# Start-up rescheduling of the GNN layer: weight-load semaphores split by consumer, third early group's layer norm and the residual load moved later

A Trainium2 kernel in raw Bass, reviewed for correctness before it was run.

## The reference

~~~python
import numpy as np
import jax
import jax.numpy as jnp
def _softmax(x, axis=-1):
    return jax.nn.softmax(x, axis=axis)
def _gelu(x):
    return jax.nn.gelu(x, approximate=True)
def _silu(x):
    return jax.nn.silu(x)
def _sigmoid(x):
    return jax.nn.sigmoid(x)
def _layernorm(x, axis=-1, eps=1e-05):
    m = jnp.mean(x, axis=axis, keepdims=True)
    v = jnp.var(x, axis=axis, keepdims=True)
    return (x - m) / jnp.sqrt(v + eps)
def _scatter_add(tgt, idx, src, axis=0):
    return tgt.at[idx].add(src)
def _segment_sum(src, seg, n):
    return jax.ops.segment_sum(src, seg, n)
kernel_name = 'mk_gnn_preln_d1_gnn_r8_38d407'
def setup_inputs(seed: int=0):
    np.random.seed(seed)
    _w = jnp.asarray
    def _rec_inputs():
        import jax
        import jax.numpy as jnp
        _gk = jax.random.key(seed)
        x = -0.0001006 + 1 * jax.random.normal(jax.random.fold_in(_gk, 1), (6250, 96), jnp.float32)
        _s = jax.random.randint(jax.random.fold_in(_gk, 2), (50000,), 0, 6250, jnp.int32)
        _d = jax.random.randint(jax.random.fold_in(_gk, 3), (50000,), 0, 6250, jnp.int32)
        _loop = jnp.arange(6250, dtype=jnp.int32)
        src = jnp.concatenate([_s, _d, _loop])
        dst = jnp.concatenate([_d, _s, _loop])
        _o = jnp.argsort(dst, stable=True)
        src = src[_o]
        dst = dst[_o]
        edge_attr_96 = 5.93493e-05 + 1.00006 * jax.random.normal(jax.random.fold_in(_gk, 11), (106250, 96), jnp.float32)
        return (x, src, dst, edge_attr_96)
    x, src, dst, edge_attr_96 = _rec_inputs()
    def _L0_gnn_setup():
        import jax, jax.numpy as jnp
        import numpy as np
        N_NODES = 6250
        N_EDGES = 100000
        NIN = 96
        NOUT = 96
        key = jax.random.key(seed)
        ks = jax.random.split(key, 10)
        s = 1.0 / np.sqrt(NIN)
        so = 1.0 / np.sqrt(NOUT)
        return {'x': jax.random.normal(ks[0], (N_NODES, NIN), dtype=jnp.float32), 'edge_index': jax.random.randint(ks[1], (2, N_EDGES), 0, N_NODES, dtype=jnp.int64), 'edge_attr': jax.random.normal(ks[2], (N_EDGES, NIN), dtype=jnp.float32), 'W_edge': jax.random.uniform(ks[3], (NIN, NIN), jnp.float32, -s, s), 'b_edge': jax.random.uniform(ks[4], (NIN,), jnp.float32, -s, s), 'eps': jnp.zeros((), dtype=jnp.float32), 'W1': jax.random.uniform(ks[5], (NOUT, NIN), jnp.float32, -s, s), 'b1': jax.random.uniform(ks[6], (NOUT,), jnp.float32, -s, s), 'W2': jax.random.uniform(ks[7], (NOUT, NOUT), jnp.float32, -so, so), 'b2': jax.random.uniform(ks[8], (NOUT,), jnp.float32, -so, so)}
    _L0_gnn_all = _L0_gnn_setup()
    _L0_gnn_in = {k: v for k, v in _L0_gnn_all.items() if k in ('W_edge', 'b_edge', 'eps', 'W1', 'b1', 'W2', 'b2')}
    del _L0_gnn_all
    return {'x': x, 'src': src, 'dst': dst, 'edge_attr_96': edge_attr_96, 'L0_gnn_W_edge': _L0_gnn_in['W_edge'], 'L0_gnn_b_edge': _L0_gnn_in['b_edge'], 'L0_gnn_eps': _L0_gnn_in['eps'], 'L0_gnn_W1': _L0_gnn_in['W1'], 'L0_gnn_b1': _L0_gnn_in['b1'], 'L0_gnn_W2': _L0_gnn_in['W2'], 'L0_gnn_b2': _L0_gnn_in['b2']}
def reference(x, src, dst, edge_attr_96, L0_gnn_W_edge, L0_gnn_b_edge, L0_gnn_eps, L0_gnn_W1, L0_gnn_b1, L0_gnn_W2, L0_gnn_b2):
    import jax
    import jax.numpy as jnp
    def _L0_gnn_ref(x, edge_index, edge_attr, W_edge, b_edge, eps, W1, b1, W2, b2):
        import jax, jax.numpy as jnp
        import numpy as np
        N_NODES = 6250
        N_EDGES = 100000
        NIN = 96
        NOUT = 96
        ea = edge_attr @ W_edge.T + b_edge
        src, dst = (edge_index[0], edge_index[1])
        msg = jax.nn.relu(x[src] + ea)
        aggr = jax.ops.segment_sum(msg, dst, num_segments=N_NODES)
        h = (1.0 + eps) * x + aggr
        h = jax.nn.relu(h @ W1.T + b1)
        return h @ W2.T + b2
    edge_index = jnp.stack([src, dst])
    h = jnp.maximum(_layernorm(x, axis=-1), 0.0)
    x = x + _L0_gnn_ref(h, edge_index, edge_attr_96, L0_gnn_W_edge, L0_gnn_b_edge, L0_gnn_eps, L0_gnn_W1, L0_gnn_b1, L0_gnn_W2, L0_gnn_b2)
    return x
_drawn_inputs = setup_inputs
def setup_inputs(seed=0):
    import zlib
    import numpy as np
    out = dict(_drawn_inputs(seed))
    spreads = {}
    factors = {'L0_gnn_b1': 6.168}
    for name, (base, spread) in spreads.items():
        noise = np.random.default_rng([zlib.crc32(name.encode()), seed]).standard_normal(out[name].shape)
        drawn = base * np.exp(spread * noise) if base else spread * noise
        out[name] = jnp.asarray(drawn.astype(out[name].dtype))
    for name, factor in factors.items():
        out[name] = (out[name] * factor).astype(out[name].dtype)
    return out
~~~

## The kernel before

This version passed the check below.

~~~python
from contextlib import ExitStack
import numpy as np
import concourse.bass as bass
from concourse import mybir
ALU = mybir.AluOpType
ACT = mybir.ActivationFunctionType
F32 = mybir.dt.float32
I32 = mybir.dt.int32
AX = mybir.AxisListType
EDGE_TILE = 128
GROUP_TILES = 10
HALF_TILES = 5
WINDOW = 128
BANK = 512
NODE_TILE = 128
CHUNK_TILES = 4
EARLY = 3
RING = 4
LN_EPS = 1e-5
def gnn_layer(nc, x, edge_blocks, edge_tail, src_blocks, dst_tiles, src_tail, dst_tail, dst_rows, w_edge_t, b_edge,
              eps, w1_t, b1, w2_t, b2, out):
    N, D = x.shape
    GROUPS, _, GE = edge_blocks.shape
    TAIL = edge_tail.shape[1]
    ROWS = GROUPS + 1
    ROUNDS = (GROUPS - EARLY) // RING
    HALF = HALF_TILES * D
    TILES = -(-N // NODE_TILE)
    CHUNK = CHUNK_TILES * NODE_TILE
    CHUNKS = N // CHUNK
    LAST = N - CHUNKS * CHUNK
    NODE_PARTS = next(p for p in range(128, 0, -1) if N % p == 0)
    NODE_COLS = N // NODE_PARTS
    CUT = max(1, NODE_COLS * 9 // 40)
    cuts = [(0, CUT), (CUT, 2 * CUT), (2 * CUT, 3 * CUT), (3 * CUT, NODE_COLS)]
    TURN = BANK // NODE_PARTS
    TURNS = -(-NODE_COLS // TURN)
    assert GE == GROUP_TILES * EDGE_TILE and 0 < TAIL <= EDGE_TILE
    assert GROUPS == EARLY + ROUNDS * RING and RING % 2 == 0 and HALF <= BANK and D % 32 == 0 and D < 128
    assert 0 < LAST <= NODE_TILE and CHUNK <= BANK and 2 * ROWS <= BANK
    def buffer_of(g):
        return (g - EARLY) % 2
    h_table = nc.dram_tensor("h_table", (N, D), F32, kind="Internal").ap()
    with ExitStack() as ctx:
        def sb(name, shape, dt=F32):
            return ctx.enter_context(nc.sbuf_tensor(name, shape, dt))
        def psum(name):
            return ctx.enter_context(nc.psum_tensor(name, [128, BANK], F32))
        def sem(name):
            return ctx.enter_context(nc.semaphore(name))
        x_nodes = sb("x_nodes", [NODE_PARTS, NODE_COLS * D])
        h_nodes = sb("h_nodes", [NODE_PARTS, NODE_COLS * D])
        result = sb("result", [128, (CHUNKS * CHUNK_TILES + 1) * D])
        early_rows = sb("early_rows", [128, EARLY * GROUP_TILES * D])
        early_src = sb("early_src", [128, EARLY, GROUP_TILES], I32)
        LN_COLS = NODE_COLS + EARLY * GROUP_TILES
        stats = sb("stats", [128, LN_COLS, 6])
        mean_twice = sb("mean_twice", [128, LN_COLS])
        mean_gap = sb("mean_gap", [128, LN_COLS])
        square_sum = sb("square_sum", [128, LN_COLS])
        gap_term = sb("gap_term", [128, LN_COLS])
        std = sb("std", [128, LN_COLS])
        rstd = sb("rstd", [128, LN_COLS])
        shift = sb("shift", [128, LN_COLS])
        eps_col = sb("eps_col", [128, 1])
        acc = sb("acc", [D, N + 2 * WINDOW])
        eps_in = sb("eps_in", [D, 1])
        one_eps = sb("one_eps", [D, 1])
        w_edge = sb("w_edge", [D + 1, D])
        w1 = sb("w1", [D, D])
        b1_col = sb("b1_col", [D, 1])
        w2 = sb("w2", [D + 1, D])
        ident = sb("ident", [128, 128])
        iota_sb = sb("iota_sb", [128, WINDOW])
        dst_by_row = sb("dst_by_row", [ROWS, GE], I32)
        first_last = sb("first_last", [ROWS, 2])
        bounds_f = sb("bounds_f", [128, 2 * ROWS])
        bounds_i = sb("bounds_i", [1, 2 * ROWS], I32)
        least_later = sb("least_later", [1, GROUPS])
        least_chunks = sb("least_chunks", [1, GROUPS])
        chunk_passed = sb("chunk_passed", [1, GROUPS, CHUNKS])
        chunks_free = sb("chunks_free", [1, GROUPS])
        limits = sb("limits", [1, GROUPS], I32)
        edge_in = [sb(f"edge_in{b}", [D + 1, GE]) for b in range(2)]
        src_in_sb = [sb(f"src{r}", [128, GROUP_TILES], I32) for r in range(RING)]
        dst_all = sb("dst_all", [128, GROUPS * GROUP_TILES], I32)
        gathered = [sb(f"gathered{r}", [128, GROUP_TILES * D]) for r in range(RING)]
        msg = [sb(f"msg{b}", [128, GROUP_TILES * D]) for b in range(2)]
        dst_rel = [sb(f"dst_rel{b}", [128, GROUP_TILES]) for b in range(2)]
        select = [sb(f"select{b}", [128, GROUP_TILES, WINDOW]) for b in range(2)]
        dst_rel_tail = sb("dst_rel_tail", [TAIL, 1])
        select_tail = sb("select_tail", [TAIL, 1, WINDOW])
        edge_tail_in = sb("edge_tail_in", [D + 1, TAIL])
        src_tail_in = sb("src_tail_in", [TAIL, 1], I32)
        dst_tail_in = sb("dst_tail_in", [TAIL, 1], I32)
        gathered_tail = sb("gathered_tail", [TAIL, D])
        msg_tail = sb("msg_tail", [TAIL, D])
        hidden = sb("hidden", [D + 1, CHUNK])
        edge_ps = [[psum(f"edge_ps{b}{i}") for i in range(2)] for b in range(2)]
        agg_ps = psum("agg_ps")
        iota_ps = psum("iota_ps")
        work_ps = [psum(f"work_ps{b}") for b in range(2)]
        early_src_in = sem("early_src_in")
        x_in = [sem(f"x_in{i}") for i in range(len(cuts))]
        result_in = sem("result_in")
        dst_in = sem("dst_in")
        dst_all_in = sem("dst_all_in")
        weights_in = sem("weights_in")
        tail_in = sem("tail_in")
        ident_made = sem("ident_made")
        iota_made = sem("iota_made")
        iota_copied = sem("iota_copied")
        ones_set = sem("ones_set")
        one_eps_set = sem("one_eps_set")
        dve_step = sem("dve_step")
        variance_done = sem("variance_done")
        std_done = sem("std_done")
        scales_done = sem("scales_done")
        early_done = sem("early_done")
        h_done = [sem(f"h_done{i}") for i in range(len(cuts))]
        table_stored = sem("table_stored")
        bounds_min_max = sem("bounds_min_max")
        bounds_spread = sem("bounds_spread")
        bounds_ready = sem("bounds_ready")
        h_turned = sem("h_turned")
        acc_ready = sem("acc_ready")
        edges_in = [sem(f"edges_in{b}") for b in range(2)]
        src_in = [sem(f"src_in{r}") for r in range(RING)]
        early_in = [[sem(f"early_in{g}{i}") for i in range(2)] for g in range(EARLY)]
        gather_in = [[sem(f"gather_in{r}{i}") for i in range(2)] for r in range(RING)]
        gather_cleared = sem("gather_cleared")
        tail_gather_in = sem("tail_gather_in")
        tail_edge_done = sem("tail_edge_done")
        tail_added = sem("tail_added")
        tail_relu_done = sem("tail_relu_done")
        edge_done = sem("edge_done")
        added = sem("added")
        relu_done = sem("relu_done")
        offsets_made = sem("offsets_made")
        select_made = sem("select_made")
        agg_done = sem("agg_done")
        acc_summed = sem("acc_summed")
        more_offsets_made = sem("more_offsets_made")
        more_select_made = sem("more_select_made")
        more_agg_done = sem("more_agg_done")
        more_acc_summed = sem("more_acc_summed")
        mlp1_done = sem("mlp1_done")
        mlp_relu_done = sem("mlp_relu_done")
        mlp2_done = sem("mlp2_done")
        result_done = sem("result_done")
        stored = sem("stored")
        N_WEIGHTS = 7
        N_TAIL = 3
        def in_cols(array, cut):
            return array.rearrange("(p j) d -> p j d", j=NODE_COLS)[:, cut[0]:cut[1], :]
        def in_tiles(buffer, j0, j1):
            return buffer[:, j0 * D:j1 * D].rearrange("p (j d) -> p j d", d=D)
        last_rows = slice(CHUNKS * CHUNK, N)
        last_cols = slice(CHUNKS * CHUNK_TILES * D, (CHUNKS * CHUNK_TILES + 1) * D)
        out_chunks = out[0:CHUNKS * CHUNK, :].rearrange("(c p k) d -> c p (k d)", k=CHUNK_TILES, p=NODE_TILE)
        x_chunks = x[0:CHUNKS * CHUNK, :].rearrange("(c p k) d -> p c (k d)", k=CHUNK_TILES, p=NODE_TILE)
        acc_nodes = acc[:, 0:N].rearrange("d (p j) -> d j p", j=NODE_COLS)
        def step_of(g):
            return g if isinstance(g, int) and g < EARLY else EARLY if isinstance(g, int) and g == GROUPS else g + 1
        def first_at(g):
            return bounds_i[0:1, bass.ds(ROWS - 1 - g, 1)]
        def last_at(g):
            return bounds_i[0:1, bass.ds(2 * ROWS - 1 - g, 1)]
        def load_bounds(eng, g):
            return (eng.value_load(first_at(g), min_val=0, max_val=N - 1),
                    eng.value_load(last_at(g), min_val=0, max_val=N - 1))
        def limit_at(g):
            return limits[0:1, bass.ds(GROUPS - 2 - g, 1)]
        def early_mlp(eng, next_chunk, limit, one_chunk):
            with eng.If_lt(next_chunk, limit):
                with eng.Fori(eng.snap(next_chunk), limit) as c:
                    one_chunk(c)
                eng.reg_mov(next_chunk, limit)
        block = ctx.enter_context(nc.Block())
        @block.sync
        def _(sp):
            sp.dma_start(early_src[:], src_blocks[0:EARLY].rearrange("g e t -> e g t")).then_inc(early_src_in, 16)
            for i, cut in enumerate(cuts):
                sp.dma_start(in_tiles(x_nodes, *cut), in_cols(x, cut)).then_inc(x_in[i], 16)
            for r in range(RING):
                sp.dma_start(src_in_sb[r][:], src_blocks[EARLY + r]).then_inc(src_in[r], 16)
            sp.dma_start(w_edge[0:D, :], w_edge_t).then_inc(weights_in, 16)
            sp.dma_start(w_edge[D:D + 1, :], b_edge.rearrange("(a d) -> a d", a=1)).then_inc(weights_in, 16)
            sp.dma_start(src_tail_in[:], src_tail.rearrange("(e a) -> e a", a=1)).then_inc(tail_in, 16)
            sp.dma_start(dst_tail_in[:], dst_tail.rearrange("(e a) -> e a", a=1)).then_inc(tail_in, 16)
            sp.dma_start(edge_tail_in[0:D, :], edge_tail).then_inc(tail_in, 16)
            sp.dma_start(eps_in[:], eps.rearrange("(a b) -> a b", a=1).broadcast_to((D, 1))).then_inc(weights_in, 16)
            for i, cut in enumerate(cuts):
                sp.wait_ge(h_done[i], 1)
                sp.dma_start(in_cols(h_table, cut), in_tiles(h_nodes, *cut)).then_inc(table_stored, 16)
            sp.dma_start(dst_by_row[:], dst_rows).then_inc(dst_in, 16)
            def load_edges(g, b):
                edges_at = edge_blocks[bass.ds(g, 1)].rearrange("a d e -> (a d) e")
                sp.dma_start(edge_in[b][0:D, :], edges_at).then_inc(edges_in[b], 16)
            for g in range(2):
                load_edges(g, buffer_of(g))
            sp.dma_start(dst_all[:], dst_tiles).then_inc(dst_all_in, 16)
            sp.dma_start(w1[:], w1_t).then_inc(weights_in, 16)
            sp.dma_start(b1_col[:], b1.rearrange("(d a) -> d a", a=1)).then_inc(weights_in, 16)
            sp.dma_start(w2[0:D, :], w2_t).then_inc(weights_in, 16)
            sp.dma_start(w2[D:D + 1, :], b2.rearrange("(a d) -> a d", a=1)).then_inc(weights_in, 16)
            sp.dma_start(result[:, 0:CHUNKS * CHUNK_TILES * D].rearrange("p (c i) -> p c i", c=CHUNKS), x_chunks
                         ).then_inc(result_in, 16)
            sp.dma_start(result[0:LAST, last_cols], x[last_rows, :]).then_inc(result_in, 16)
            def load_edges_when_free(g, b):
                sp.wait_ge(edge_done, g - 1)
                load_edges(g, b)
            for g in range(2, EARLY + 2):
                load_edges_when_free(g, buffer_of(g))
            next_chunk = sp.alloc_register("sp_chunk")
            sp.reg_mov(next_chunk, 0)
            def store_chunk(c):
                sp.wait_ge(result_done, c + 2)
                sp.dma_start(out_chunks[bass.ds(c, 1)].rearrange("a p i -> (a p) i"),
                             result[:, bass.ds(c * (CHUNK_TILES * D), CHUNK_TILES * D)]).then_inc(stored, 16)
            sp.wait_ge(bounds_ready, 3)
            with sp.Fori(0, ROUNDS - 1) as q:
                for r in range(RING):
                    load_edges_when_free(EARLY + RING * q + r + 2, r % 2)
                limit = sp.value_load(limit_at(EARLY - 1 + RING * q), min_val=0, max_val=CHUNKS)
                early_mlp(sp, next_chunk, limit, store_chunk)
            for g in range(GROUPS - 2, GROUPS):
                load_edges_when_free(g, buffer_of(g))
            limit = sp.value_load(limit_at(GROUPS - 2), min_val=0, max_val=CHUNKS)
            early_mlp(sp, next_chunk, limit, store_chunk)
            early_mlp(sp, next_chunk, CHUNKS, store_chunk)
            sp.wait_ge(result_done, CHUNKS + 2)
            sp.dma_start(out[last_rows, :], result[0:LAST, last_cols]).then_inc(stored, 16)
            sp.wait_ge(stored, 16 * (CHUNKS + 1))
        @block.gpsimd
        def _(pool):
            nc.gpsimd.memset(ident[:], 0.0).then_inc(ident_made, 1)
            pool.wait_ge(ident_made, 1)
            nc.gpsimd.affine_select(out=ident[:], in_=ident[:], compare_op=ALU.not_equal, fill=1.0, base=0,
                                    pattern=[[-1, 128]], channel_multiplier=1).then_inc(ident_made, 1)
            nc.gpsimd.iota(iota_sb[:], [[1, WINDOW]], base=0, channel_multiplier=0,
                           allow_small_or_imprecise_dtypes=True).then_inc(iota_made, 1)
            pool.wait_ge(early_src_in, 16)
            for g in range(EARLY):
                for t in range(GROUP_TILES):
                    at = (g * GROUP_TILES + t) * D
                    nc.gpsimd.indirect_dma_start(
                        out=early_rows[:, at:at + D], out_offset=None, in_=x,
                        in_offset=bass.IndirectOffsetOnAxis(ap=early_src[:, g, t:t + 1], axis=0),
                    ).then_inc(early_in[g][t // HALF_TILES], 16)
            def gather_group(r):
                for t in range(GROUP_TILES):
                    nc.gpsimd.indirect_dma_start(
                        out=gathered[r][:, t * D:(t + 1) * D], out_offset=None, in_=h_table,
                        in_offset=bass.IndirectOffsetOnAxis(ap=src_in_sb[r][:, t:t + 1], axis=0),
                    ).then_inc(gather_in[r][t // HALF_TILES], 16)
            pool.wait_ge(table_stored, 16 * len(cuts))
            for r in range(RING):
                pool.wait_ge(src_in[r], 16)
                gather_group(r)
            pool.wait_ge(tail_in, 16 * N_TAIL)
            nc.gpsimd.indirect_dma_start(
                out=gathered_tail[:], out_offset=None, in_=h_table,
                in_offset=bass.IndirectOffsetOnAxis(ap=src_tail_in[:, 0:1], axis=0),
            ).then_inc(tail_gather_in, 16)
            with pool.Fori(1, ROUNDS) as q:
                for r in range(RING):
                    pool.wait_ge(src_in[r], 16 * q + 16).then_inc(gather_cleared, 1)
                    pool.wait_ge(added, 2 * RING * q + 2 * (EARLY + r - RING + 1)).then_inc(gather_cleared, 1)
                    gather_group(r)
        early_cols = [(NODE_COLS + g * GROUP_TILES, NODE_COLS + (g + 1) * GROUP_TILES) for g in range(EARLY)]
        @block.scalar
        def _(act):
            act.wait_ge(iota_made, 1)
            nc.scalar.copy(iota_ps[:, 0:WINDOW], iota_sb[:]).then_inc(iota_copied, 1)
            sets = [0]
            def deviation(cols, parts):
                sets[0] += 1
                act.wait_ge(variance_done, sets[0])
                nc.scalar.activation(std[0:parts, cols[0]:cols[1]], square_sum[0:parts, cols[0]:cols[1]], ACT.Sqrt,
                                     bias=eps_col[0:parts, 0:1], scale=1.0 / D).then_inc(std_done, 1)
            def normalise(out_rows, rows, col, parts):
                return nc.scalar.activation(out_rows, rows, ACT.Relu, bias=shift[0:parts, col:col + 1],
                                            scale=rstd[0:parts, col:col + 1])
            def early_h(g):
                act.wait_ge(scales_done, len(cuts) + g)
                for t in range(GROUP_TILES):
                    rows = early_rows[:, (g * GROUP_TILES + t) * D:(g * GROUP_TILES + t + 1) * D]
                    last = normalise(rows, rows, early_cols[g][0] + t, 128)
                last.then_inc(early_done, 1)
            deviation(cuts[0], NODE_PARTS)
            for i, (j0, j1) in enumerate(cuts[:-1]):
                act.wait_ge(scales_done, i + 1)
                for j in range(j0, j1):
                    if j == j1 - 3:
                        deviation(cuts[i + 1], NODE_PARTS)
                    last = normalise(h_nodes[:, j * D:(j + 1) * D], x_nodes[:, j * D:(j + 1) * D], j, NODE_PARTS)
                last.then_inc(h_done[i], 1)
            for g in range(EARLY):
                deviation(early_cols[g], 128)
                early_h(g)
            act.wait_ge(one_eps_set, 1)
            for c in range(TURNS):
                j0, j1 = c * TURN, min((c + 1) * TURN, NODE_COLS)
                act.wait_ge(h_turned, c + 1)
                nc.scalar.activation(
                    acc_nodes[:, j0:j1, :],
                    work_ps[c % 2][0:D, 0:(j1 - j0) * NODE_PARTS].rearrange("d (j p) -> d j p", p=NODE_PARTS),
                    ACT.Copy, scale=one_eps[:, 0:1]).then_inc(acc_ready, 1)
            def relu_half(b, i, count):
                act.wait_ge(added, count)
                nc.scalar.activation(msg[b][:, i * HALF:(i + 1) * HALF], msg[b][:, i * HALF:(i + 1) * HALF],
                                     ACT.Relu).then_inc(relu_done, 1)
            for g in range(EARLY):
                for i in range(2):
                    relu_half(buffer_of(g), i, 2 * g + i + 1)
            act.wait_ge(tail_added, 1)
            nc.scalar.activation(msg_tail[:], msg_tail[:], ACT.Relu).then_inc(tail_relu_done, 1)
            def group_relus(q, r, load_next):
                for i in range(2):
                    relu_half(r % 2, i, 2 * RING * q + 2 * (EARLY + r) + i + 1)
                if load_next:
                    act.dma_start(src_in_sb[r][:], src_blocks[bass.ds(EARLY + RING * (q + 1) + r, 1)].rearrange(
                        "a e t -> (a e) t")).then_inc(src_in[r], 16)
            with act.Fori(0, ROUNDS - 1) as q:
                for r in range(RING):
                    group_relus(q, r, True)
            for r in range(RING):
                group_relus(ROUNDS - 1, r, False)
        @block.tensor
        def _(pe):
            def edge_features(b):
                for t in range(GROUP_TILES):
                    at = (t % HALF_TILES) * D
                    mm = pe.matmul(edge_ps[b][t // HALF_TILES][:, at:at + D],
                                   edge_in[b][:, t * EDGE_TILE:(t + 1) * EDGE_TILE], w_edge[:],
                                   start=True, stop=True)
                mm.then_inc(edge_done, 1)
            pe.wait_ge(ident_made, 2)
            pe.wait_ge(bounds_min_max, 2)
            for k in range(2):
                mm = pe.matmul(agg_ps[:, k * ROWS:(k + 1) * ROWS], first_last[:, k:k + 1].broadcast_to((ROWS, 128)),
                               ident[0:ROWS, 0:ROWS], start=True, stop=True)
            mm.then_inc(bounds_spread, 1)
            for i in range(len(cuts)):
                pe.wait_ge(h_done[i], 1)
            for c in range(TURNS):
                if c >= 2:
                    pe.wait_ge(acc_ready, c - 1)
                for j in range(c * TURN, min((c + 1) * TURN, NODE_COLS)):
                    k = j % TURN
                    mm = pe.transpose(work_ps[c % 2][0:D, k * NODE_PARTS:(k + 1) * NODE_PARTS],
                                      h_nodes[:, j * D:(j + 1) * D], ident[0:NODE_PARTS, 0:NODE_PARTS])
                mm.then_inc(h_turned, 1)
            more_windows = pe.alloc_register("pe_more_windows")
            pe.reg_mov(more_windows, 1)
            next_base = pe.alloc_register("pe_next_base")
            next_chunk = pe.alloc_register("pe_chunk")
            pe.reg_mov(next_chunk, 0)
            def window_sums(messages, selection, t0, t1, tiles, parts):
                for t in range(t0, t1):
                    mm = pe.matmul(agg_ps[0:D, 0:WINDOW], messages[0:parts, t * D:(t + 1) * D],
                                   selection[0:parts, t, :], start=(t == 0), stop=(t == tiles - 1))
                return mm
            def sum_messages(g, messages, selection, relus, tiles, parts):
                step = step_of(g)
                first, last = load_bounds(pe, g)
                windows_before = pe.snap(more_windows)
                pe.wait_ge(more_acc_summed, windows_before)
                pe.wait_ge(acc_summed, step + 1)
                pe.wait_ge(select_made, step + 1)
                done = 0
                for sem_, count, upto in relus:
                    pe.wait_ge(sem_, count)
                    mm = window_sums(messages, selection, done, upto, tiles, parts)
                    done = upto
                mm.then_inc(agg_done, 1)
                pe.reg_mov(next_base, first + WINDOW)
                with pe.If_lt(next_base, last + 1):
                    with pe.Fori(first + WINDOW, last + 1, WINDOW):
                        this_window = pe.snap(more_windows)
                        pe.wait_ge(acc_summed, step + 2)
                        pe.wait_ge(more_acc_summed, this_window)
                        pe.wait_ge(more_select_made, this_window)
                        window_sums(messages, selection, 0, tiles, tiles, parts).then_inc(more_agg_done, 1)
                        pe.reg_add(more_windows, more_windows, 1)
            def mlp_chunk(g, c, at, n, tiles):
                windows_before = pe.snap(more_windows)
                pe.wait_ge(acc_summed, step_of(g) + 2)
                pe.wait_ge(more_acc_summed, windows_before)
                pe.matmul(work_ps[0][0:D, 0:n], w1[:], acc[:, bass.ds(at, n)], start=True, stop=True
                          ).then_inc(mlp1_done, 1)
                pe.wait_ge(result_done, c + 1)
                pe.wait_ge(mlp_relu_done, c + 1)
                for k in range(tiles):
                    mm = pe.matmul(work_ps[1][0:n // tiles, k * D:(k + 1) * D],
                                   hidden[:, 0:n].rearrange("d (p k) -> d k p", k=tiles)[:, k, :],
                                   w2[:], start=True, stop=True)
                mm.then_inc(mlp2_done, 1)
            def mlp_up_to(g, limit):
                early_mlp(pe, next_chunk, limit, lambda c: mlp_chunk(g, c, c * CHUNK, CHUNK, CHUNK_TILES))
            def sum_group(g, b):
                sum_messages(g, msg[b], select[b], [(relu_done, 2 * g + 1, HALF_TILES), (relu_done, 2 * g + 2, GROUP_TILES)],
                             GROUP_TILES, 128)
            def features_ahead(b, arrived):
                pe.wait_ge(edges_in[b], arrived)
                edge_features(b)
            pe.wait_ge(weights_in, 16 * N_WEIGHTS)
            pe.wait_ge(ones_set, 1)
            for g in range(2):
                pe.wait_ge(edges_in[buffer_of(g)], 16)
                edge_features(buffer_of(g))
            pe.wait_ge(bounds_ready, 3)
            for g in range(EARLY):
                if g == EARLY - 1:
                    pe.wait_ge(tail_in, 16 * N_TAIL)
                    pe.matmul(work_ps[0][0:TAIL, 0:D], edge_tail_in[:], w_edge[:], start=True, stop=True
                              ).then_inc(tail_edge_done, 1)
                sum_group(g, buffer_of(g))
                features_ahead(buffer_of(g), 16 * ((g + 2) // 2 + 1))
            sum_messages(GROUPS, msg_tail, select_tail, [(tail_relu_done, 1, 1)], 1, TAIL)
            with pe.Fori(0, ROUNDS - 1) as q:
                for r in range(RING):
                    g = EARLY + RING * q + r
                    sum_group(g, r % 2)
                    if r == RING - 1:
                        mlp_up_to(g, pe.value_load(limit_at(g), min_val=0, max_val=CHUNKS))
                    features_ahead(r % 2, 16 * ((RING // 2) * q + (EARLY + r + 2) // 2 + 1))
            for g in range(GROUPS - RING, GROUPS):
                sum_group(g, buffer_of(g))
                if g + 2 < GROUPS:
                    features_ahead(buffer_of(g), 16 * ((g + 2) // 2 + 1))
                if g == GROUPS - 2:
                    mlp_up_to(g, pe.value_load(limit_at(g), min_val=0, max_val=CHUNKS))
            mlp_up_to(GROUPS - 1, CHUNKS)
            mlp_chunk(GROUPS - 1, CHUNKS, CHUNKS * CHUNK, LAST, 1)
        @block.vector
        def _(dve):
            steps = [0]
            def ordered(instruction):
                steps[0] += 1
                instruction.then_inc(dve_step, 1)
                dve.wait_ge(dve_step, steps[0])
            nc.vector.memset(eps_col[:], LN_EPS)
            nc.vector.memset(acc[:, N:N + 2 * WINDOW], 0.0).then_inc(acc_summed, 1)
            for b in range(2):
                nc.vector.memset(edge_in[b][D:D + 1, :], 1.0)
            nc.vector.memset(edge_tail_in[D:D + 1, :], 1.0)
            nc.vector.memset(hidden[D:D + 1, :], 1.0).then_inc(ones_set, 1)
            sets = [0]
            def statistics(rows, cols, parts):
                a, b = cols
                for j in range(b - a):
                    last = nc.vector.bn_stats(stats[0:parts, a + j, :], rows[:, j, :])
                ordered(last)
                even, odd = (stats[0:parts, a:b, k] for k in (1, 4))
                gap, squares = mean_gap[0:parts, a:b], square_sum[0:parts, a:b]
                nc.vector.tensor_tensor(mean_twice[0:parts, a:b], even, odd, ALU.add)
                nc.vector.tensor_tensor(squares, stats[0:parts, a:b, 2], stats[0:parts, a:b, 5], ALU.add)
                ordered(nc.vector.tensor_tensor(gap, even, odd, ALU.subtract))
                ordered(nc.vector.scalar_tensor_tensor(out=gap_term[0:parts, a:b], in0=gap, scalar=D / 4.0, in1=gap,
                                                       op0=ALU.mult, op1=ALU.mult))
                nc.vector.tensor_tensor(squares, squares, gap_term[0:parts, a:b], ALU.add).then_inc(variance_done, 1)
                sets[0] += 1
                return sets[0]
            def invert(cols, order, parts):
                dve.wait_ge(std_done, order)
                ordered(nc.vector.reciprocal(rstd[0:parts, cols[0]:cols[1]], std[0:parts, cols[0]:cols[1]]))
            def spread_over(column, cols):
                return column[0:NODE_PARTS, cols[0]:cols[1]].unsqueeze(2).broadcast_to(
                    (NODE_PARTS, cols[1] - cols[0], D))
            def scales(cols, order, parts):
                a, b = cols
                invert(cols, order, parts)
                nc.vector.scalar_tensor_tensor(out=shift[0:parts, a:b], in0=mean_twice[0:parts, a:b], scalar=-0.5,
                                               in1=rstd[0:parts, a:b], op0=ALU.mult, op1=ALU.mult
                                               ).then_inc(scales_done, 1)
            def node_statistics(i):
                dve.wait_ge(x_in[i], 16)
                return statistics(in_tiles(x_nodes, *cuts[i]), cuts[i], NODE_PARTS)
            def early_statistics(g):
                for i in range(2):
                    dve.wait_ge(early_in[g][i], 16 * HALF_TILES)
                return statistics(in_tiles(early_rows, g * GROUP_TILES, (g + 1) * GROUP_TILES), early_cols[g], 128)
            for i in range(len(cuts) - 1):
                scales(cuts[i], node_statistics(i), NODE_PARTS)
            order = node_statistics(len(cuts) - 1)
            h3 = in_tiles(h_nodes, *cuts[-1])
            ordered(nc.vector.scalar_tensor_tensor(out=h3, in0=spread_over(mean_twice, cuts[-1]), scalar=-0.5,
                                                   in1=in_tiles(x_nodes, *cuts[-1]), op0=ALU.mult, op1=ALU.add))
            invert(cuts[-1], order, NODE_PARTS)
            nc.vector.scalar_tensor_tensor(out=h3, in0=h3, scalar=0.0, in1=spread_over(rstd, cuts[-1]),
                                           op0=ALU.max, op1=ALU.mult).then_inc(h_done[len(cuts) - 1], 1)
            scales(early_cols[0], early_statistics(0), 128)
            dve.wait_ge(dst_in, 16)
            nc.vector.tensor_reduce(first_last[:, 0:1], dst_by_row[:], AX.X, ALU.min).then_inc(bounds_min_max, 1)
            nc.vector.tensor_reduce(first_last[:, 1:2], dst_by_row[:], AX.X, ALU.max).then_inc(bounds_min_max, 1)
            for g in range(1, EARLY):
                scales(early_cols[g], early_statistics(g), 128)
            dve.wait_ge(weights_in, 16 * N_WEIGHTS)
            nc.vector.tensor_scalar(one_eps[:], eps_in[:], 1.0, None, ALU.add).then_inc(one_eps_set, 1)
            dve.wait_ge(bounds_spread, 1)
            nc.vector.tensor_copy(bounds_f[:], agg_ps[:, 0:2 * ROWS]).then_inc(bounds_ready, 1)
            nc.vector.tensor_copy(bounds_i[:], agg_ps[0:1, 0:2 * ROWS]).then_inc(bounds_ready, 1)
            dve.wait_ge(bounds_ready, 2)
            ordered(nc.vector.tensor_tensor_scan(least_later[:], bounds_f[0:1, 1:ROWS], bounds_f[0:1, 1:ROWS],
                                                 float(N), ALU.min, ALU.min))
            ordered(nc.vector.tensor_scalar(least_chunks[:], least_later[:], 1.0 / CHUNK, None, ALU.mult))
            dve.wait_ge(iota_made, 1)
            ordered(nc.vector.tensor_tensor(
                chunk_passed[:], least_chunks[:].unsqueeze(2).broadcast_to((1, GROUPS, CHUNKS)),
                iota_sb[0:1, 1:CHUNKS + 1].unsqueeze(1).broadcast_to((1, GROUPS, CHUNKS)), ALU.is_ge))
            ordered(nc.vector.tensor_reduce(chunks_free[:], chunk_passed[:], AX.X, ALU.add))
            nc.vector.tensor_copy(limits[:], chunks_free[:]).then_inc(bounds_ready, 1)
            dve.wait_ge(bounds_ready, 3)
            nc.vector.memset(mean_gap[:], 0.0).then_inc(result_done, 1)
            nc.vector.memset(gap_term[:], 0.0).then_inc(more_acc_summed, 1)
            more_windows = dve.alloc_register("dve_more_windows")
            dve.reg_mov(more_windows, 1)
            next_base = dve.alloc_register("dve_next_base")
            next_chunk = dve.alloc_register("dve_chunk")
            dve.reg_mov(next_chunk, 0)
            dve.wait_ge(iota_copied, 1)
            def select_window(selection, offsets, parts, tiles):
                return nc.vector.tensor_tensor(
                    selection[0:parts, 0:tiles, :],
                    iota_ps[0:parts, 0:WINDOW].unsqueeze(1).broadcast_to((parts, tiles, WINDOW)),
                    offsets[0:parts, 0:tiles].unsqueeze(2).broadcast_to((parts, tiles, WINDOW)), ALU.is_equal)
            def begin(g, source, selection, offsets, parts, tiles):
                nc.vector.tensor_scalar(offsets[0:parts, 0:tiles], source, bounds_f[0:parts, bass.ds(ROWS - 1 - g, 1)],
                                        None, ALU.subtract).then_inc(offsets_made, 1)
                dve.wait_ge(offsets_made, step_of(g) + 1)
                select_window(selection, offsets, parts, tiles).then_inc(select_made, 1)
            def finish(g, selection, offsets, parts, tiles):
                first, last = load_bounds(dve, g)
                windows_before = dve.snap(more_windows)
                dve.wait_ge(agg_done, step_of(g) + 1)
                dve.wait_ge(acc_summed, step_of(g) + 1)
                dve.wait_ge(more_acc_summed, windows_before)
                nc.vector.tensor_tensor(acc[:, bass.ds(first, WINDOW)], acc[:, bass.ds(first, WINDOW)],
                                        agg_ps[0:D, 0:WINDOW], ALU.add).then_inc(acc_summed, 1)
                dve.reg_mov(next_base, first + WINDOW)
                with dve.If_lt(next_base, last + 1):
                    with dve.Fori(first + WINDOW, last + 1, WINDOW) as base:
                        this_window = dve.snap(more_windows)
                        nc.vector.tensor_scalar(offsets[0:parts, 0:tiles], offsets[0:parts, 0:tiles], float(-WINDOW), None,
                                                ALU.add).then_inc(more_offsets_made, 1)
                        dve.wait_ge(more_offsets_made, this_window)
                        select_window(selection, offsets, parts, tiles).then_inc(more_select_made, 1)
                        dve.wait_ge(more_agg_done, this_window)
                        dve.wait_ge(acc_summed, step_of(g) + 2)
                        dve.wait_ge(more_acc_summed, this_window)
                        nc.vector.tensor_tensor(acc[:, bass.ds(base, WINDOW)], acc[:, bass.ds(base, WINDOW)],
                                                agg_ps[0:D, 0:WINDOW], ALU.add).then_inc(more_acc_summed, 1)
                        dve.reg_add(more_windows, more_windows, 1)
            def add_half(g, b, i, rows):
                dve.wait_ge(edge_done, g + 1)
                nc.vector.tensor_tensor(msg[b][:, i * HALF:(i + 1) * HALF], edge_ps[b][i][:, 0:HALF],
                                        rows, ALU.add).then_inc(added, 1)
            def mlp_chunk(c, at, n, tiles):
                parts = min(n, NODE_TILE)
                dve.wait_ge(mlp1_done, c + 1)
                nc.vector.tensor_scalar(hidden[0:D, 0:n], work_ps[0][0:D, 0:n], b1_col[:, 0:1], 0.0, ALU.add, ALU.max
                                        ).then_inc(mlp_relu_done, 1)
                dve.wait_ge(mlp2_done, c + 1)
                nc.vector.tensor_tensor(result[0:parts, bass.ds(at, tiles * D)],
                                        result[0:parts, bass.ds(at, tiles * D)],
                                        work_ps[1][0:parts, 0:tiles * D], ALU.add).then_inc(result_done, 1)
            def whole_chunk(c):
                mlp_chunk(c, c * (CHUNK_TILES * D), CHUNK, CHUNK_TILES)
            def mlp_up_to(limit):
                early_mlp(dve, next_chunk, limit, whole_chunk)
            def begin_group(g, b):
                begin(g, dst_all[:, bass.ds(g * GROUP_TILES, GROUP_TILES)], select[b], dst_rel[b], 128, GROUP_TILES)
            def finish_group(g, b):
                finish(g, select[b], dst_rel[b], 128, GROUP_TILES)
            def add_early(g):
                dve.wait_ge(early_done, g + 1)
                for i in range(2):
                    add_half(g, buffer_of(g), i, early_rows[:, (2 * g + i) * HALF:(2 * g + i + 1) * HALF])
            def add_group(g, r, gathered_by):
                for i in range(2):
                    dve.wait_ge(gather_in[r][i], gathered_by)
                    add_half(g, r % 2, i, gathered[r][:, i * HALF:(i + 1) * HALF])
            dve.wait_ge(dst_all_in, 16)
            begin_group(0, buffer_of(0))
            for g in range(EARLY):
                add_early(g)
                if g + 1 < EARLY:
                    begin_group(g + 1, buffer_of(g + 1))
                else:
                    dve.wait_ge(tail_in, 16 * N_TAIL)
                    begin(GROUPS, dst_tail_in[:, 0:1], select_tail, dst_rel_tail, TAIL, 1)
                if g == 0:
                    dve.wait_ge(acc_ready, TURNS)
                finish_group(g, buffer_of(g))
            dve.wait_ge(tail_edge_done, 1)
            dve.wait_ge(tail_gather_in, 16)
            nc.vector.tensor_tensor(msg_tail[:], work_ps[0][0:TAIL, 0:D], gathered_tail[:], ALU.add
                                    ).then_inc(tail_added, 1)
            begin_group(EARLY, 0)
            finish(GROUPS, select_tail, dst_rel_tail, TAIL, 1)
            dve.wait_ge(result_in, 16 * 2)
            with dve.Fori(0, ROUNDS - 1) as q:
                for r in range(RING):
                    g = EARLY + RING * q + r
                    add_group(g, r, 16 * HALF_TILES * (q + 1))
                    begin_group(g + 1, (r + 1) % 2)
                    finish_group(g, r % 2)
                mlp_up_to(dve.value_load(limit_at(g), min_val=0, max_val=CHUNKS))
            for r in range(RING):
                g = GROUPS - RING + r
                add_group(g, r, 16 * HALF_TILES * ROUNDS)
                if g + 1 < GROUPS:
                    begin_group(g + 1, (r + 1) % 2)
                finish_group(g, r % 2)
                if g == GROUPS - 2:
                    mlp_up_to(dve.value_load(limit_at(g), min_val=0, max_val=CHUNKS))
            mlp_up_to(CHUNKS)
            mlp_chunk(CHUNKS, CHUNKS * CHUNK_TILES * D, LAST, 1)
def kernel(x, src, dst, edge_attr_96, L0_gnn_W_edge, L0_gnn_b_edge, L0_gnn_eps, L0_gnn_W1, L0_gnn_b1, L0_gnn_W2,
           L0_gnn_b2):
    import concourse.bacc as bacc
    from concourse.bass_utils import run_bass_kernel_spmd
    x, src, dst, edge = (np.asarray(a) for a in (x, src, dst, edge_attr_96))
    E, D = edge.shape
    GE = GROUP_TILES * EDGE_TILE
    groups = E // GE
    body = groups * GE
    def by_tile(index):
        return index[:body].reshape(groups, GROUP_TILES, EDGE_TILE).transpose(0, 2, 1)
    laid_out = {
        "x": x,
        "edge_blocks": edge[:body].reshape(groups, GE, D).transpose(0, 2, 1),
        "edge_tail": edge[body:].T,
        "src_blocks": by_tile(src),
        "dst_tiles": dst[:body].reshape(-1, EDGE_TILE).T,
        "src_tail": src[body:],
        "dst_tail": dst[body:],
        "dst_rows": np.pad(dst, (0, body + GE - E), mode="edge").reshape(groups + 1, GE)[::-1],
        "w_edge_t": np.asarray(L0_gnn_W_edge).T,
        "b_edge": np.asarray(L0_gnn_b_edge),
        "eps": np.asarray(L0_gnn_eps).reshape(1),
        "w1_t": np.asarray(L0_gnn_W1).T,
        "b1": np.asarray(L0_gnn_b1),
        "w2_t": np.asarray(L0_gnn_W2).T,
        "b2": np.asarray(L0_gnn_b2),
    }
    nc = bacc.Bacc("TRN2", target_bir_lowering=False, num_devices=1)
    arrays, args = {}, {}
    for name, a in laid_out.items():
        a = np.ascontiguousarray(a)
        arrays[f"{name}_dram"] = a
        args[name] = nc.dram_tensor(f"{name}_dram", a.shape, mybir.dt.from_np(a.dtype), kind="ExternalInput").ap()
    out = nc.dram_tensor("out_dram", x.shape, F32, kind="ExternalOutput").ap()
    gnn_layer(nc, out=out, **args)
    result = run_bass_kernel_spmd(nc, [arrays], core_ids=[0])
    return result.results[0]["out_dram"]
~~~

## The change

The change shortens the path to the first edge group. Edge weights, eps and the MLP weights get separate semaphores, so TensorE can start edge features and VectorE can form 1+eps without waiting for MLP weights that are queued late. The layer-norm work of the last early group moves behind the accumulator initialisation on ScalarE and behind the first window selection on VectorE. The residual load of `result` is issued after the first edge prefetches, and the two counter-seeding memsets write a tiny `counted` tile instead of two statistics buffers.

~~~diff
--- before.py
+++ after.py
@@ -61,8 +61,9 @@
         gap_term = sb("gap_term", [128, LN_COLS])
         std = sb("std", [128, LN_COLS])
         rstd = sb("rstd", [128, LN_COLS])
         shift = sb("shift", [128, LN_COLS])
+        counted = sb("counted", [1, 2])
         eps_col = sb("eps_col", [128, 1])
         acc = sb("acc", [D, N + 2 * WINDOW])
         eps_in = sb("eps_in", [D, 1])
         one_eps = sb("one_eps", [D, 1])
@@ -104,8 +105,10 @@
         x_in = [sem(f"x_in{i}") for i in range(len(cuts))]
         result_in = sem("result_in")
         dst_in = sem("dst_in")
         dst_all_in = sem("dst_all_in")
+        w_edge_in = sem("w_edge_in")
+        eps_arrived = sem("eps_arrived")
         weights_in = sem("weights_in")
         tail_in = sem("tail_in")
         ident_made = sem("ident_made")
         iota_made = sem("iota_made")
@@ -148,9 +151,9 @@
         mlp_relu_done = sem("mlp_relu_done")
         mlp2_done = sem("mlp2_done")
         result_done = sem("result_done")
         stored = sem("stored")
-        N_WEIGHTS = 7
+        N_WEIGHTS = 4
         N_TAIL = 3
         def in_cols(array, cut):
             return array.rearrange("(p j) d -> p j d", j=NODE_COLS)[:, cut[0]:cut[1], :]
         def in_tiles(buffer, j0, j1):
@@ -183,14 +186,14 @@
             for i, cut in enumerate(cuts):
                 sp.dma_start(in_tiles(x_nodes, *cut), in_cols(x, cut)).then_inc(x_in[i], 16)
             for r in range(RING):
                 sp.dma_start(src_in_sb[r][:], src_blocks[EARLY + r]).then_inc(src_in[r], 16)
-            sp.dma_start(w_edge[0:D, :], w_edge_t).then_inc(weights_in, 16)
-            sp.dma_start(w_edge[D:D + 1, :], b_edge.rearrange("(a d) -> a d", a=1)).then_inc(weights_in, 16)
+            sp.dma_start(w_edge[0:D, :], w_edge_t).then_inc(w_edge_in, 16)
+            sp.dma_start(w_edge[D:D + 1, :], b_edge.rearrange("(a d) -> a d", a=1)).then_inc(w_edge_in, 16)
             sp.dma_start(src_tail_in[:], src_tail.rearrange("(e a) -> e a", a=1)).then_inc(tail_in, 16)
             sp.dma_start(dst_tail_in[:], dst_tail.rearrange("(e a) -> e a", a=1)).then_inc(tail_in, 16)
             sp.dma_start(edge_tail_in[0:D, :], edge_tail).then_inc(tail_in, 16)
-            sp.dma_start(eps_in[:], eps.rearrange("(a b) -> a b", a=1).broadcast_to((D, 1))).then_inc(weights_in, 16)
+            sp.dma_start(eps_in[:], eps.rearrange("(a b) -> a b", a=1).broadcast_to((D, 1))).then_inc(eps_arrived, 16)
             for i, cut in enumerate(cuts):
                 sp.wait_ge(h_done[i], 1)
                 sp.dma_start(in_cols(h_table, cut), in_tiles(h_nodes, *cut)).then_inc(table_stored, 16)
             sp.dma_start(dst_by_row[:], dst_rows).then_inc(dst_in, 16)
@@ -203,16 +206,16 @@
             sp.dma_start(w1[:], w1_t).then_inc(weights_in, 16)
             sp.dma_start(b1_col[:], b1.rearrange("(d a) -> d a", a=1)).then_inc(weights_in, 16)
             sp.dma_start(w2[0:D, :], w2_t).then_inc(weights_in, 16)
             sp.dma_start(w2[D:D + 1, :], b2.rearrange("(a d) -> a d", a=1)).then_inc(weights_in, 16)
-            sp.dma_start(result[:, 0:CHUNKS * CHUNK_TILES * D].rearrange("p (c i) -> p c i", c=CHUNKS), x_chunks
-                         ).then_inc(result_in, 16)
-            sp.dma_start(result[0:LAST, last_cols], x[last_rows, :]).then_inc(result_in, 16)
             def load_edges_when_free(g, b):
                 sp.wait_ge(edge_done, g - 1)
                 load_edges(g, b)
             for g in range(2, EARLY + 2):
                 load_edges_when_free(g, buffer_of(g))
+            sp.dma_start(result[:, 0:CHUNKS * CHUNK_TILES * D].rearrange("p (c i) -> p c i", c=CHUNKS), x_chunks
+                         ).then_inc(result_in, 16)
+            sp.dma_start(result[0:LAST, last_cols], x[last_rows, :]).then_inc(result_in, 16)
             next_chunk = sp.alloc_register("sp_chunk")
             sp.reg_mov(next_chunk, 0)
             def store_chunk(c):
                 sp.wait_ge(result_done, c + 2)
@@ -295,9 +298,9 @@
                     if j == j1 - 3:
                         deviation(cuts[i + 1], NODE_PARTS)
                     last = normalise(h_nodes[:, j * D:(j + 1) * D], x_nodes[:, j * D:(j + 1) * D], j, NODE_PARTS)
                 last.then_inc(h_done[i], 1)
-            for g in range(EARLY):
+            for g in range(EARLY - 1):
                 deviation(early_cols[g], 128)
                 early_h(g)
             act.wait_ge(one_eps_set, 1)
             for c in range(TURNS):
@@ -306,8 +309,10 @@
                 nc.scalar.activation(
                     acc_nodes[:, j0:j1, :],
                     work_ps[c % 2][0:D, 0:(j1 - j0) * NODE_PARTS].rearrange("d (j p) -> d j p", p=NODE_PARTS),
                     ACT.Copy, scale=one_eps[:, 0:1]).then_inc(acc_ready, 1)
+            deviation(early_cols[EARLY - 1], 128)
+            early_h(EARLY - 1)
             def relu_half(b, i, count):
                 act.wait_ge(added, count)
                 nc.scalar.activation(msg[b][:, i * HALF:(i + 1) * HALF], msg[b][:, i * HALF:(i + 1) * HALF],
                                      ACT.Relu).then_inc(relu_done, 1)
@@ -404,13 +409,14 @@
                              GROUP_TILES, 128)
             def features_ahead(b, arrived):
                 pe.wait_ge(edges_in[b], arrived)
                 edge_features(b)
-            pe.wait_ge(weights_in, 16 * N_WEIGHTS)
+            pe.wait_ge(w_edge_in, 16 * 2)
             pe.wait_ge(ones_set, 1)
             for g in range(2):
                 pe.wait_ge(edges_in[buffer_of(g)], 16)
                 edge_features(buffer_of(g))
+            pe.wait_ge(weights_in, 16 * N_WEIGHTS)
             pe.wait_ge(bounds_ready, 3)
             for g in range(EARLY):
                 if g == EARLY - 1:
                     pe.wait_ge(tail_in, 16 * N_TAIL)
@@ -446,8 +452,10 @@
             for b in range(2):
                 nc.vector.memset(edge_in[b][D:D + 1, :], 1.0)
             nc.vector.memset(edge_tail_in[D:D + 1, :], 1.0)
             nc.vector.memset(hidden[D:D + 1, :], 1.0).then_inc(ones_set, 1)
+            dve.wait_ge(eps_arrived, 16)
+            nc.vector.tensor_scalar(one_eps[:], eps_in[:], 1.0, None, ALU.add).then_inc(one_eps_set, 1)
             sets = [0]
             def statistics(rows, cols, parts):
                 a, b = cols
                 for j in range(b - a):
@@ -494,12 +502,10 @@
             scales(early_cols[0], early_statistics(0), 128)
             dve.wait_ge(dst_in, 16)
             nc.vector.tensor_reduce(first_last[:, 0:1], dst_by_row[:], AX.X, ALU.min).then_inc(bounds_min_max, 1)
             nc.vector.tensor_reduce(first_last[:, 1:2], dst_by_row[:], AX.X, ALU.max).then_inc(bounds_min_max, 1)
-            for g in range(1, EARLY):
+            for g in range(1, EARLY - 1):
                 scales(early_cols[g], early_statistics(g), 128)
-            dve.wait_ge(weights_in, 16 * N_WEIGHTS)
-            nc.vector.tensor_scalar(one_eps[:], eps_in[:], 1.0, None, ALU.add).then_inc(one_eps_set, 1)
             dve.wait_ge(bounds_spread, 1)
             nc.vector.tensor_copy(bounds_f[:], agg_ps[:, 0:2 * ROWS]).then_inc(bounds_ready, 1)
             nc.vector.tensor_copy(bounds_i[:], agg_ps[0:1, 0:2 * ROWS]).then_inc(bounds_ready, 1)
             dve.wait_ge(bounds_ready, 2)
@@ -512,10 +518,10 @@
                 iota_sb[0:1, 1:CHUNKS + 1].unsqueeze(1).broadcast_to((1, GROUPS, CHUNKS)), ALU.is_ge))
             ordered(nc.vector.tensor_reduce(chunks_free[:], chunk_passed[:], AX.X, ALU.add))
             nc.vector.tensor_copy(limits[:], chunks_free[:]).then_inc(bounds_ready, 1)
             dve.wait_ge(bounds_ready, 3)
-            nc.vector.memset(mean_gap[:], 0.0).then_inc(result_done, 1)
-            nc.vector.memset(gap_term[:], 0.0).then_inc(more_acc_summed, 1)
+            nc.vector.memset(counted[:, 0:1], 0.0).then_inc(result_done, 1)
+            nc.vector.memset(counted[:, 1:2], 0.0).then_inc(more_acc_summed, 1)
             more_windows = dve.alloc_register("dve_more_windows")
             dve.reg_mov(more_windows, 1)
             next_base = dve.alloc_register("dve_next_base")
             next_chunk = dve.alloc_register("dve_chunk")
@@ -583,8 +589,9 @@
                     dve.wait_ge(gather_in[r][i], gathered_by)
                     add_half(g, r % 2, i, gathered[r][:, i * HALF:(i + 1) * HALF])
             dve.wait_ge(dst_all_in, 16)
             begin_group(0, buffer_of(0))
+            scales(early_cols[EARLY - 1], early_statistics(EARLY - 1), 128)
             for g in range(EARLY):
                 add_early(g)
                 if g + 1 < EARLY:
                     begin_group(g + 1, buffer_of(g + 1))
~~~

## The check

The check is the build for the chip, then a run in the instruction-level simulator with its race detector on. The run must end, and the outputs must be finite and agree with the reference within bounds. The ways it can end:

A. it passes
B. a data race: two accesses to the same memory (SBUF, PSUM or DRAM) that nothing orders, a PSUM bank conflict among them
C. a semaphore race: a wait that different increments can meet, or an increment or clear that is not ordered with a wait and can change what the wait sees
D. deadlock or hang: instructions wait on each other for ever, whether the build finds the cycle, the simulator stops, or the run times out
E. NaN or inf turns up in an output or on the way
F. wrong values: finite, but they differ from the reference by more than the check allows
G. a read of memory that was never written or still holds another tile's data, or an access out of bounds
H. the build refuses the kernel: no space, an operand or instruction that the hardware rules do not allow, or a check of the builder such as low-precision accumulation
I. the chip stops the program with an error

## The review, before the run

Sizes: N=6250, D=96, GROUPS=83, TAIL=10, ROUNDS=20, NODE_PARTS=125, NODE_COLS=50, TURNS=13, CHUNKS=12, LAST=106.

**Weight semaphores.** `w_edge_in` receives two DMAs and PE waits for `16 * 2`. `eps_arrived` receives one and DVE waits for 16. `weights_in` keeps w1, b1, w2 and b2, so `N_WEIGHTS = 4` is exact. Every wait is for the full sum, so no partial DMA count can satisfy it. PE reads `w_edge` only after `w_edge_in`, and it reads w1 and w2 only after the moved `weights_in` wait.

**b1_col, the least trusted place.** DVE no longer waits on `weights_in`, yet `mlp_chunk` reads `b1_col`. The read follows `dve.wait_ge(mlp1_done, c + 1)`. PE raises `mlp1_done` only after passing `pe.wait_ge(weights_in, 16 * N_WEIGHTS)`. The order is therefore DMA, PE, DVE. The passing version already relied on this kind of chain: ACT reads `x_nodes` after `scales_done`, and only DVE waited on `x_in`.

**one_eps.** The eps DMA is issued before SP's first `h_done` wait, so the early DVE wait cannot block in a cycle. ACT still waits on `one_eps_set` before using the scale.

**Counts for the moved layer norm.**
- DVE statistics sets are numbered 1–4 for the cuts, then 5, 6 and 7 for the early groups.
- ACT calls `deviation` in the same order, with the seventh call after the 13 accumulator copies. `variance_done` and `std_done` therefore match at 7.
- `scales_done` reaches 3 after three cuts, then 4, 5 and 6, against waits for 4+g.
- `early_done` reaches 3 against `g + 1`.
- `dve_step` is counted in emission order and no loop lies between the calls.

**Deadlock.** DVE waits for `std_done` 7, which ACT reaches after 13 waits on `h_turned`. PE's transposes need `ident_made`, `bounds_min_max`, all of `h_done`, and `acc_ready` from earlier copies. Every DVE instruction behind these precedes the blocking wait. ACT's group-0 ReLUs follow `early_h(2)`, while DVE's `add_early(0)` needs only `early_done` 1 and `edge_done` 1. The graph has no cycle.

**SP order.** The result loads now follow `load_edges_when_free(4)`, which needs `edge_done` 3. That needs `sum_group(0)` and group 2's features. DVE waits on `result_in` only after finishing groups 0–2 and the tail, so it does not hold up those steps. The MLP weight DMAs still precede the first edge wait in the queue. DVE waits for both result DMAs (32) before any MLP chunk.

**Buffers.**
- Statistics columns are disjoint per group: group 2 owns 70–79 of 80.
- ACT normalises group 2 in place in `early_rows` while DVE may read group 0 there; the columns do not overlap.
- `begin_group(0)` writes only `dst_rel[1]` and `select[1]`, which the statistics never use.
- `edge_in` is refilled only after `edge_done`. That may now happen before the MLP weights land, which is harmless.

**PSUM.** `work_ps[0]` is last read by ACT in turn 12. PE's tail matmul into it follows waits on `relu_done` for groups 0 and 1, and those ReLUs come after all the turns in ACT's stream. `agg_ps` is rewritten only after `bounds_ready` 3. `edge_ps` keeps its ordering through added, ReLU and PE. No new bank pairing lacks an order.

**counted.** It has two distinct elements that are written and never read. It still seeds `result_done` and `more_acc_summed` with 1, as the PE and SP waits assume. Dropping the memsets of `mean_gap` and `gap_term` exposes no unwritten bytes, because every column read is written first by the same statistics set.

**Space and numerics.** SBUF use is about 160 KiB per partition, with 8 bytes added. Semaphores number under 100 of the 256 on the core, of which some are reserved. The arithmetic is unchanged, so the values should match the passing version.

Chances: A 0.93, B 0.025, C 0.01, D 0.015, E 0.003, F 0.007, G 0.004, H 0.004, I 0.002.

Forecast: A.

## The result

The version passed the check.

## Which parts matter

Each of these was run through the same check:

- the change without its part at lines 152 to 192 (from `N_WEIGHTS = 7`) of the kernel before: deadlocked ("DeadlockException: Deadlock detected! / simulate(): machine quiescent with 37 timeline(s) still parked — deadlock: /   core 0 I-2128: parked on SemWait { wait: SyncWait { sync_type: semaphore, id: 109, ant_name: Some("eps_arrived"), wait_mode: sem_ge_imm, wait_value: Some(16), wait_reg: None }, receive_overhead_ns: 7 }")
- the change without its part at lines 207 to 215 (from `sp.dma_start(result[:, 0:CHUNKS * CHUNK_TILES * D].rearrange("p (c i) `) of the kernel before: passed the check
- the change without its part at lines 498 to 587 (from `for g in range(1, EARLY):`) of the kernel before: passed the check

## Why

Two of the three runs with a part left out still pass. One deadlocks, and it marks where the change depends on itself.

**Split weight semaphores.** `weights_in` used to take seven DMAs. Now `w_edge_in` takes two, `eps_arrived` one and `weights_in` four. The waits are `16 * 2`, 16 and `16 * N_WEIGHTS` with `N_WEIGHTS = 4`, so each is for the full sum.

The run without lines 152 to 192 leaves all seven DMAs on `weights_in`. In VectorE's stream, `dve.wait_ge(eps_arrived, 16)` stands before the first statistics. In SP's stream the eps DMA stands before the first `h_done` wait, but there it raises `weights_in`. Nothing then raises `eps_arrived`, and the tool names that wait with value 16. A smaller slip, `N_WEIGHTS` left at 7, would make TensorE wait for 112 against a total of 64 (not run). A deadlock would also follow from issuing the eps DMA after `sp.wait_ge(h_done[i], 1)`: SP would wait for `h_done`, which needs the statistics behind VectorE's eps wait (not run).

**`b1_col`.** VectorE lost its own wait on `weights_in`. Its read in `mlp_chunk` comes after `dve.wait_ge(mlp1_done, c + 1)`, and TensorE raises `mlp1_done` only behind `pe.wait_ge(weights_in, 16 * N_WEIGHTS)`. The run without lines 498 to 587 restores the direct wait and passes, and so does the full change, so the chain through TensorE is enough.

**Last early group on ScalarE.** `deviation(early_cols[EARLY - 1], 128)` is still the seventh set, matching VectorE's seventh `variance_done`. `scales_done` reaches 6 and `early_done` reaches 3 as waited for.

The ScalarE move needs `one_eps` to stand before that group's `scales` in VectorE's stream. In ScalarE's stream `act.wait_ge(one_eps_set, 1)` now precedes the seventh deviation. In the old VectorE stream, `scales` of that group preceded the `one_eps` instruction. With ScalarE moved and both `one_eps` and that group's `scales` in their old VectorE places, VectorE would wait for `std_done` 7 from ScalarE, and ScalarE for `one_eps_set` from VectorE (not run). By the code, either the early `one_eps` or the VectorE move breaks this cycle; the change makes both.

The run without lines 498 to 587 keeps both `one_eps` instructions. The second write is harmless by the code: it follows `std_done` 7, which ScalarE raises after all 13 copies that read `one_eps`.

**Last early group on VectorE.** It sits after `begin_group(0, buffer_of(0))` and waits for ScalarE's 13 copies. These need the transposes, whose inputs (`bounds_min_max`, `h_done`) VectorE has already raised or let be raised. The run without lines 498 to 587 keeps the old place and passes, so with `one_eps` early this move is not needed to pass the check.

**Residual load.** VectorE waits for `result_in` only before its main loop. SP issues the loads after group 4's edges, which need `edge_done` 3, raised after `sum_group(0)`. The run that keeps the earlier place also passes. Placed behind SP's `Fori`, the loads would never issue. SP would stop at group 7's load, waiting for `edge_done` 6. That needs `sum_group(3)`, whose messages VectorE adds only behind the `result_in` wait (not run).

**Reuse.** The tail matmul into `work_ps[0]` follows the `relu_done` waits of groups 0 and 1, and ScalarE issues those ReLUs after its last copy out of that bank.

The runs do not isolate the ScalarE move, the moved TensorE wait or the early `one_eps` instruction. What is said of them rests on the code alone. No timing is shown.

## On a chip

A simulator pass leaves open how DMA completions and engine speeds interleave on a chip, and whether the new order is faster at all; nothing shown settles either. The waits on the three weight semaphores are for full sums, which is what the Trainium skill's page "DMA: Bandwidth & Descriptors" requires before landed data may be read.

## The review in hindsight

The forecast of A was right. The deciding steps were the count of all three weight semaphores and the chain for `b1_col`, written as "The order is therefore DMA, PE, DVE." The run that restores the direct wait and the full change both pass, which agrees.

One real gap is in the deadlock paragraph. It lists what stands before `std_done` 7 as "13 waits on `h_turned`" and leaves out `act.wait_ge(one_eps_set, 1)`, which now also precedes that deviation. The wait is mentioned under "one_eps", but the review does not say that the `one_eps` instruction must stand before the last early group's `scales` in VectorE's stream, or the ScalarE move closes a cycle. The conclusion was not affected, since the instruction does stand early.

## What to carry to other kernels

When one semaphore is split by consumer, move the increments, the waits and the totals together. The run that kept the old increments stopped at a wait nothing could meet.
When work is moved behind a wait on one engine, list every wait it now stands behind, and check that the engine raising each one does not first need the moved work.
Before dropping a direct wait, check that every later read is still ordered behind the DMAs it needs, for example by the reader's own wait for their full total (as with `eps_arrived`) or by another engine's signal that was itself raised behind such a wait (as with `mlp1_done`).
